# A change to a kernel

A Trainium2 kernel in Tile. Each change is traced through the code before it is run; then its result is given, and at the end why.

## The inputs

From the reference program:

~~~python
kernel_name = 'mk_perceiver_d1_seqx_r2_46bd22'
~~~

The reference program's inputs, by name, type and shape:

~~~text
x: float32 [16, 64, 2048]
ctx_4096: float32 [16, 1601, 2048]
L0_xattn_conv_w: float32 [1, 2, 7]
L0_xattn_bn_gamma: float32 [1]
L0_xattn_bn_beta: float32 [1]
L0_attn_wq: float32 [2048, 2048]
L0_attn_wk: float32 [2048, 512]
L0_attn_wv: float32 [2048, 512]
L0_attn_wo: float32 [2048, 2048]
L0_ffn_gate_w: float32 [8, 2048]
L0_ffn_base_w: float32 [2048, 2048]
L0_ffn_base_b: float32 [2048]
L0_ffn_lora_A: float32 [8, 16, 2048]
L0_ffn_lora_B: float32 [8, 2048, 16]
~~~

## The kernel

This version passes the check below. Parts that the changes do not touch are left out, as marked.

~~~python
from contextlib import ExitStack
import numpy as np
import concourse.bass as bass
import concourse.tile as tile
from concourse import mybir
from concourse._compat import with_exitstack
F32 = mybir.dt.float32
F32R = mybir.dt.float32r
U8 = mybir.dt.uint8
F8 = mybir.dt.float8e4
AF = mybir.ActivationFunctionType
ALU = mybir.AluOpType
AX = mybir.AxisListType
P = 128
B, S, D = 16, 64, 2048
T = B * S
NC = D // P
CTX = 1601
K_TOP = 38
# ... lines 20 to 22 left out
E, R = 8, 16
HALF = T // 2
HB = B // 2
CK = 4
REST = CTX - S
CUT = 53
G = 4
SIGNED = 1, 2, 2, 2
# ... lines 31 to 44 stand in the diff
GONE = float(np.finfo(np.float32).min)
PAD = -3.0e38
C_ID, C_COS, C_SIN, C_MASK, C_ONE, C_SHIFT = 0, 128, 192, 256, 320, 321
N_SHIFT = 390
N_CONST = C_SHIFT + N_SHIFT
def constants():
    c = np.zeros((P, N_CONST), np.float32)
    c[:, C_ID:C_ID + P] = np.eye(P, dtype=np.float32)
    freqs = np.float32(1.0) / np.float32(10000.0) ** (
        np.arange(0, HD, 2, dtype=np.float32) / np.float32(HD))
    ang = np.outer(np.arange(S, dtype=np.float32), freqs.astype(np.float32)).astype(np.float32)
    c[:, C_COS:C_COS + S] = np.tile(np.cos(ang).T, (4, 1))
    sin = np.sin(ang).T
    c[:, C_SIN:C_SIN + S] = np.concatenate([-sin, sin, -sin, sin])
    q = np.arange(P)[:, None] % S
    c[:, C_MASK:C_MASK + S] = np.where(np.arange(S)[None, :] > q, np.float32(-1e30), np.float32(0))
    c[:, C_ONE] = 1.0
# ... lines 62 to 85 stand in the diff
    psj = ctx.enter_context(tc.tile_pool(name="psj", bufs=4, space=PSUM))
    psa = ctx.enter_context(tc.tile_pool(name="psa", bufs=4, space=PSUM))
    dram = ctx.enter_context(tc.tile_pool(name="dram", bufs=1, space=bass.MemoryType.DRAM))
    def bank(name):
        return psa.tile([P, 512], F32, tag="psa", name=name)
    def jbank(name):
        return psj.tile([P, 512], F32, tag="psj", name=name)
    mean_w = const.tile([P, P], F32, name="mean_w")
# ... lines 94 to 98 left out
    csb = const.tile([P, C_SHIFT], F32, name="csb")
    nc.scalar.dma_start(out=csb, in_=cst[:, :C_SHIFT])
    ident = csb[:, C_ID:C_ID + P]
# ... lines 102 to 107 left out
    mean0 = const.tile([P, T], F32, name="mean0")
    mean1 = const.tile([P, HALF], F32, name="mean1")
    rstds = const.tile([P, 2, HALF], F32, name="rstds")
    rs = const.tile([P, 2], F32, name="rs")
# ... lines 112 to 116 left out
    def less_mean(k):
        x = X[0][k]
        pd = bank(f"pd_{k}")
        nc.tensor.matmul(pd, ident, x, start=True, stop=False)
        nc.tensor.matmul(pd, minus, mean0[:, :HALF], start=False, stop=True)
        nc.scalar.copy(x, pd)
    def crucial_any(ap, pooled):
        for b in range(B):
# ... lines 125 to 134 left out
                last = ap.tile([P, 72], F32, tag="last", name=f"any_last_{b}_{k}")
# ... lines 136 to 139 left out
            mk = ap.tile([P, NC, S], U8, tag="mk", name=f"any_mk_{b}", bufs=1)
# ... lines 141 to 152 left out
    def pool_features(f, mk, x, out, eng=nc.vector):
        nc.vector.tensor_tensor(f, mk, x, ALU.mult)
        yield
        for side in range(2):
            for what, op in enumerate((ALU.max, ALU.add)):
                nc.vector.tensor_reduce(out[:, what, side], f, AX.X, op)
                yield
            if side == 0:
                for i in range(0, f.shape[1], 4):
                    part = slice(i, min(i + 4, f.shape[1]))
                    eng.tensor_tensor(f[:, part], x[:, part], f[:, part], ALU.subtract)
                    yield
    def pool_batch(f, mk, x, out, nm):
# ... lines 166 to 177 stand in the diff
        for i in range(0, NC, NC // 2):
            ks = slice(i, i + NC // 2)
            rest = jbank(f"prest_{nm}_{i}").rearrange("p (k c) -> p k c", c=S)
            nc.tensor.matmul(rest, ident, x[:, ks], start=True, stop=False)
            nc.tensor.matmul(rest, minus, f[:, ks], start=False, stop=True)
            yield
            nc.vector.tensor_reduce(out[:, 0, 1, ks], rest, AX.X, ALU.max)
    def crucial(cp, pooled, over, bands, convolve, prefetch, after):
        columns = tc.tile_pool(name="columns", bufs=1)
        close = columns.__exit__
        columns = columns.__enter__()
        group = {}
        def column_tile(nm):
            return columns.tile([P, REST], F32, tag="ctx", name=nm, bufs=CTX_BUFS)
        def load(g):
            b, k = divmod(g * G, NC)
            cs = [column_tile(f"ctx{g}_{i}") for i in range(G)]
            for i in range(G):
                nc.sync.dma_start(out=cs[i], in_=cT[b, (k + i) * P:(k + i + 1) * P, S:])
            group[g] = {"c": cs}
        icst = cp.tile([P, N_IDX], F32, name="icst")
        nc.scalar.dma_start(out=icst, in_=idx)
        quarter = cp.tile([P, P], F8, name="quarter")
        nc.vector.tensor_scalar(quarter, ident, 0.25, None, ALU.mult, saturate=False)
        enc = cp.tile([P, B * NC], F32, name="enc")
# ... lines 203 to 208 stand in the diff
            nc.sync.dma_start(
                out=x.rearrange("p b k c -> p b (k c)"),
                in_=xr_d[j * n:(j + 1) * n, :].rearrange("(b p k) c -> p b (k c)", p=P, k=NC))
        def ln1(j):
            load_x(j)
            yield from [None] * LATER
            x = pairs[j]
            cols = slice(2 * j * S, 2 * (j + 1) * S)
            rs = rstds.rearrange("p h t -> p (h t)")[:, cols]
# ... lines 218 to 220 left out
            def two(name):
                return bank(name)[:, :2 * S]
            pm = two(f"pm0_{j}")
            for k in range(NC):
                nc.tensor.matmul(pm.rearrange("p (b s) -> p b s", b=2), mean_w, x[:, :, k, :],
                                 start=(k == 0), stop=(k == NC - 1))
                if k % 4 == 3:
# ... lines 228 to 248 stand in the diff
                part = x[:, :, c * CK:(c + 1) * CK, :]
                eng.tensor_tensor(part, part, per_block(rs), ALU.mult)
                yield
        def negated(dst, p, tmp, eng):
            eng.tensor_scalar(tmp, p, 0.0, 1.0 - BELOW, ALU.is_lt, ALU.mult)
            eng.tensor_scalar(tmp, tmp, -1.0, None, ALU.add)
            eng.tensor_tensor(dst, p, tmp, ALU.mult)
        def start_batch(b):
# ... lines 257 to 259 left out
            top = q["top"] = cp.tile([P, NC, 2, 8], F32, tag="top", name=f"top_{b}", bufs=4)
# ... lines 261 to 268 left out
        def signs(out, c, bias, n=REST):
            nc.scalar.activation(junk[:, :n], c, AF.Sign, bias=bias, scale=BELOW, accum_out=out)
        def counts(out, cs, ps, nm):
            n = len(cs)
            pc = bank(f"pc_{nm}")[:, :n * CUT].rearrange("p (i c) -> p i c", i=n)
            for i in range(0, n, 2):
                y = cp.tile([P, 2, REST + 3], F8, tag="cmp", name=f"cmp_{nm}_{i}", bufs=CMP_BUFS)
                both = range(min(2, n - i))
# ... lines 277 to 321 left out
        def picked(m, top, n, nm):
            shape = list(top.shape)
            v = [cp.tile(shape[:2], F32, tag=f"pv{i}_{shape[1]}", name=f"pv{i}_{nm}", bufs=1)
                 for i in range(3)]
            eq, pr = (cp.tile(shape, F32, tag=f"pick{i}_{shape[1]}", name=f"pick{i}_{nm}", bufs=1)
                      for i in range(2))
            nc.vector.tensor_tensor(eq, icst[:, I_1:I_1 + n].unsqueeze(1).to_broadcast(shape),
                                    m.unsqueeze(2).to_broadcast(shape), ALU.is_equal)
            nc.vector.tensor_tensor(pr, eq, top, ALU.mult)
            nc.vector.tensor_reduce(v[0], pr, AX.X, ALU.add)
            nc.vector.tensor_scalar(v[2], m, 0.0, BIG, ALU.is_equal, ALU.mult)
            nc.vector.tensor_tensor(v[0], v[0], v[2], ALU.add)
            nc.vector.tensor_tensor(pr[:, :, 1:], eq[:, :, :n - 1], top[:, :, 1:], ALU.mult)
            nc.vector.tensor_reduce(v[1], pr[:, :, 1:], AX.X, ALU.add)
            return v[0], v[1]
        def end_batch(b):
            q = batch.pop(b)
            s1, s2, n3 = q["s1"], q["s2"], q["n3"]
            eng = nc.gpsimd if b < B - 1 else nc.vector
# ... lines 341 to 350 left out
            th, nxt = picked(m, q["top"][:, :, 0, :], 8, f"{b}")
# ... lines 352 to 358 left out
            if b == B - 1:
                while not go:
                    yield
                nc.vector.tensor_scalar(th_, th, go[0], None, ALU.add)
            else:
                nc.vector.tensor_copy(th_, th)
            mk = cp.tile([P, NC, S], U8, tag="mk", name=f"mk_{b}", bufs=2)
            nc.vector.tensor_tensor(mk, q["cand"], th_.unsqueeze(2).to_broadcast([P, NC, S]),
                                    ALU.is_ge)
            nc.scalar.dma_start(out=m_rows(b), in_=mk)
# ... lines 369 to 440 stand in the diff
                nc.vector.max(out=top[:, j, 0, :8], in_=c[j][:, :S])
                nc.vector.match_replace(out=left, in_to_replace=top[:, j, 0, :8],
                                        in_values=c[j][:, :S], imm_value=GONE)
                nc.vector.max(out=top[:, j, 0, 8:], in_=left)
                negated(top[:, j, 1, :], top[:, j, 0, :], neg[:, j], nc.vector)
            w, cond, other = (t([P, J], nm) for nm in ("w", "cond", "other"))
# ... lines 447 to 466 stand in the diff
                for j in range(J):
# ... lines 468 to 474 stand in the diff
                        nc.vector.tensor_scalar(dst[:, each], nv[:, each], w[:, each], limit,
                                                ALU.add, op)
                if r:
                    for j in range(J):
                        nc.vector.tensor_scalar(alt[:, j], opts[j][:, :, :r], other[:, j:j + 1],
                                                None, ALU.mult)
                    for j in range(J):
                        nc.vector.scalar_tensor_tensor(
                            nxt[:, j], opts[j][:, :, step:], cond[:, j:j + 1], alt[:, j],
# ... lines 484 to 522 stand in the diff
            for _ in range(steps):
                if next(gen, True) is True:
                    return True
            return False
        def urgent(gen):
            while True:
                with tc.high_priority(offset=HURRY):
                    if next(gen, True) is True:
                        return
                yield
        def pooling():
            for b in range(B):
# ... lines 535 to 556 stand in the diff
        for _ in start_batch(0):
            pass
        for g in range(AHEAD):
            load(g)
        norms[0] = ln1(0)
        starting = None
        for g in range(groups + 2):
# ... lines 564 to 582 left out
            for j in list(norms):
                if advance(norms[j], PN):
                    del norms[j]
                    normal.add(j)
# ... lines 587 to 612 stand in the diff
    def staged(nm, dt):
        return [pools[0].tile([P, n, HALF], dt, tag=f"stage{i}", name=f"{nm}_s{i}")
                for i, n in enumerate((NC // 2, NC // 4, NC // 4))]
    def in_stage(nm, dt):
        return [t[:, k, :] for t in staged(nm, dt) for k in range(t.shape[1])]
    with tc.tile_pool(name="gate", bufs=1, side="right") as gp:
        pooled = gp.tile([P, 2, 2, NC, B], F32, name="pooled")
        over = gp.tile([P, 1], F32, name="over")
        nc.vector.memset(over, 0.0)
        band = gp.tile([P, 2, 3 * P], F32, name="band")
# ... lines 623 to 625 left out
        part = gp.tile([P, 2], F32, name="part")
# ... lines 627 to 631 left out
        def bands():
            for ch in range(2):
                for t in range(7):
                    yield
                    shift = band_c[:, t:t + 3 * P]
                    w = wsb[:, ch * 7 + t:ch * 7 + t + 1]
                    if t == 0:
                        nc.vector.tensor_scalar(band[:, ch, :], shift, w, None, ALU.mult)
                    else:
                        nc.vector.scalar_tensor_tensor(
# ... lines 642 to 661 stand in the diff
            for what in range(2):
                if what == 0:
                    nc.vector.tensor_reduce(part, z, AX.X, ALU.add)
                else:
                    for side in range(2):
                        nc.vector.tensor_scalar(g2[:, side, :], z[:, side, :],
                                                stat[:, 0, side:side + 1], None, ALU.subtract)
# ... lines 669 to 674 left out
            nc.scalar.activation(rs, stat[:, 1, :], AF.Sqrt, bias=eps)
            nc.vector.reciprocal(rs, rs)
            for side in range(2):
                g = g2[:, side, :]
                nc.vector.tensor_scalar(g, g, rs[:, side:side + 1], gab[:, 0:1],
                                        ALU.mult, ALU.mult)
                nc.vector.tensor_scalar(g, g, gab[:, 1:2], 0.0, ALU.add, ALU.max)
# ... lines 682 to 736 stand in the diff
    tp = ctx.enter_context(tc.tile_pool(name="tp", bufs=2))
    def split(hi, lo, src):
        nc.scalar.copy(hi, src)
        nc.vector.tensor_tensor(lo, src, hi.bitcast(F32), ALU.subtract)
    def weights(src, nm, after=None):
        raw = wp.tile([P, 512], F32, tag="raw", name=f"w_{nm}", bufs=4)
        if after is not None:
            nc.vector.tensor_copy(raw[:, :1], after)
        nc.sync.dma_start(out=raw, in_=src)
        hi = wp.tile([P, 512], F32R, tag="hi", name=f"wh_{nm}", bufs=4)
        lo = wp.tile([P, 512], F32R, tag="lo", name=f"wl_{nm}")
# ... lines 748 to 756 left out
    def project(wsrc, xs, nm, last=True, order=""):
        out = jbank(f"pp_{nm}")
        w = {}
        for n, step in enumerate(ORDER[order]):
# ... lines 761 to 763 left out
            hi, lo = w[c]
# ... lines 765 to 775 left out
    def mixed(h, k, acc):
        u = tp.tile([P, HALF], F32, tag="ta", name=f"u_{h}_{k}")
        mk = masks[h][:, :, k, :]
        u3 = u.rearrange("p (b s) -> p b s", s=S)
        if h == 0 and k % 3 == 0:
            g1, g0 = (gate[:, s, k, :HB].unsqueeze(2).to_broadcast([P, HB, S]) for s in range(2))
            nc.vector.tensor_tensor(u3, mk, g1, ALU.mult)
            nc.vector.tensor_tensor(u3, u3, g0, ALU.add)
        else:
            for b in range(HB):
                g1, g0 = (gate[:, s, k, h * HB + b:h * HB + b + 1] for s in range(2))
                if b < 4:
                    nc.scalar.activation(u3[:, b], mk[:, b], AF.Identity, bias=g0, scale=g1)
                else:
                    nc.vector.tensor_scalar(u3[:, b], mk[:, b], g1, g0, ALU.mult, ALU.add)
        x = X[h][k]
        (nc.vector if h or k < 3 or k % 2 else nc.gpsimd).tensor_tensor(u, u, rstds[:, h, :], ALU.mult)
        nc.vector.scalar_tensor_tensor(x, u, 1.0, x, ALU.add, ALU.mult)
        nc.sync.dma_start(out=y_d[h][k], in_=x)
        sq = tp.tile([P, HALF], F32, tag="tb", name=f"sq1_{h}_{k}")
        nc.scalar.activation(sq, x, AF.Square)
        for sums, v in zip(acc, (sq, x)):
            if k == 0:
                nc.gpsimd.tensor_copy(sums, v)
            else:
                nc.gpsimd.tensor_tensor(sums, sums, v, ALU.add)
    def moments(h, pm, pv):
        rstd = rstds[:, h, :]
        nc.scalar.copy(mean1, pm)
        t = tp.tile([P, HALF], F32, tag="ta", name=f"m2_{h}")
        nc.vector.tensor_tensor(t, mean1, mean1, ALU.mult)
        nc.vector.tensor_tensor(t, pv, t, ALU.subtract)
        nc.scalar.activation(t, t, AF.Sqrt, bias=eps)
        nc.vector.reciprocal(rstd, t)
    def normed(h, i, k, x, low_d):
        t = tp.tile([P, HALF], F32, tag="ta", name=f"xn{h}_{k}")
        lo = tp.tile([P, HALF], F32R, tag="tb", name=f"xl{h}_{k}")
        nc.vector.tensor_tensor(t, x, mean1, ALU.subtract)
        nc.vector.tensor_tensor(t, t, rstds[:, h, :], ALU.mult)
        hi = slot(i, k, f"xh{h}", F32R)
# ... lines 816 to 823 left out
    def rotated(p, nm, dst=None):
# ... lines 825 to 832 left out
        dst = t if dst is None else dst
        nc.vector.tensor_tensor(dst, t, sw, ALU.add)
        return dst
    def keys_values0():
        pk = [bank(f"pk0_{m}") for m in range(4)]
        pv = [jbank(f"pv0_{m}") for m in range(2)]
        pm, ps = jbank("pm1_0"), jbank("ps0")
        acc = [tp.tile([P, HALF], F32, tag="sc", name="acc0")]
        cols = [slice(m * P, (m + 1) * P) for m in range(4)]
        passes = (0, 0), (1, 0), (0, 1)
        ws = {}
        def both(k):
            late = rs[:, :1] if k < 2 else None
            ws[k] = weights(wk[k], f"k0_{k}", late), weights(wv[k], f"v0_{k}", late)
        both(0)
        for k in range(NC):
            mixed(0, k, acc)
            x = HI[0][k], LO[:, k, :]
            split(*x, X[0][k])
            if k + 1 < NC:
                both(k + 1)
            w, wv_ = ws.pop(k)
            for i in range(2):
                nc.tensor.matmul(pm, mean_r, x[i], start=(k + i == 0), stop=(k == NC - 1 and i == 1))
# ... lines 857 to 878 left out
        nc.scalar.activation(by, by, AF.Sqrt, bias=eps)
        nc.vector.reciprocal(by, by)
        diag = tp.tile([P, 4, P], F32, tag="ph", name="diag")
# ... lines 882 to 891 left out
        KV = kvp.tile([P, 2, 4, HALF], F32, tag="kv", name="KV0")
        V, KT = KV[:, 0], KV[:, 1]
# ... lines 894 to 911 left out
    def keys_values(h, xs):
        KV = kvp.tile([P, 2, 4, HALF], F32, tag="kv", name=f"KV{h}")
        V, KT = KV[:, 0], KV[:, 1]
        for nm, src in (("k", wk), ("v", wv)):
# ... lines 916 to 988 left out
        def transpose(y, e):
            nm = f"{h}_{kp}_{y}_{e}"
            if e == 0:
                chances[y] = tp.tile([P, 2, HB, P], F32R, tag="pt", name=f"pt{h}_{kp}_{y}", bufs=1)
            sc = scores.pop((y, e))
            for b0 in range(0, HB, 4):
                ph = tp.tile([P, 4, 2, S], F32R, tag="ph", name=f"ph_{nm}_{b0}")
                split(ph[:, :, 0, :], ph[:, :, 1, :], sc[:, b0:b0 + 4])
                ppt = bank(f"ppt_{nm}_{b0}").rearrange("p (b n) -> p b n", n=P)
                for b in range(4):
                    nc.tensor.matmul(ppt[:, b, :], ph[:, b].rearrange("p x s -> p (x s)"),
                                     ident_r, start=True, stop=True)
                nc.scalar.copy(chances[y][:, e, b0:b0 + 4, :], ppt)
# ... lines 1002 to 1046 left out
        nc.tensor.matmul(pm, mean_w, acc, start=True, stop=True)
        nc.scalar.copy(mean1, pm)
        acc = tp.tile([P, HALF], F32, tag="sc", name=f"acc4_{h}")
# ... lines 1050 to 1057 left out
        pv = bank(f"pv3_{h}")
        nc.tensor.matmul(pv, mean_w, acc, start=True, stop=True)
        nc.scalar.activation(rstd, pv, AF.Sqrt, bias=eps)
# ... lines 1061 to 1067 left out
    raw = tp.tile([P, NC, E], F32, tag="ta", name="gw_raw")
    nc.scalar.dma_start(out=raw, in_=gw.rearrange("p (k e) -> p k e", e=E))
    split(GW[:, :, 0], GW[:, :, 1], raw)
    def experts(h, xs):
        NT = HALF // P
        pg = bank(f"pg{h}")
        for part in range(2):
# ... lines 1075 to 1089 left out
        two = tp.tile([P, NT, 8], F32, name=f"two{h}", tag="two", bufs=1)
# ... lines 1091 to 1119 left out
        both = tp.tile([P, 2, HALF], F32R, tag="pt", name=f"parts{h}", bufs=1)
# ... lines 1121 to 1123 left out
    def ffn(h, xs, low):
        cols = slice(h * HALF, (h + 1) * HALF)
# ... lines 1126 to 1141 left out
    masks = M, tp.tile([P, HB, NC, S], U8, tag="pt", name="M1", bufs=1)
    meanwhile = []
    def between(n):
        for _ in range(n):
            if meanwhile and next(meanwhile[0], True) is True:
                meanwhile.pop(0)
    def second_half():
        sums = [tp.tile([P, HALF], F32, tag="sc", name=f"acc1_{i}") for i in range(2)]
        for k in range(NC):
            x = X[1][k]
            nc.gpsimd.tensor_tensor(x, x, mean0[:, HALF:], ALU.subtract)
            mixed(1, k, sums)
            yield
        pq, pm = bank("pq1_1"), bank("pm1_1")
        nc.tensor.matmul(pq, mean_w, sums[0], start=True, stop=True)
        nc.tensor.matmul(pm, mean_w, sums[1], start=True, stop=True)
        moments(1, pm, pq)
        for k in range(NC):
            yield
            HI[1].append(normed(1, 1, k, X[1][k], l_d[0]))
    meanwhile.append(second_half())
    V, KT = keys_values0()
    QS, KS, VS = (t.rearrange("p k t -> p (k t)") for t in staged("QKV", F32R))
    QS = QS.rearrange("p (e y b r s) -> p e y b r s", e=2, y=2, b=HB, r=2)
    KS = KS.rearrange("p (e b x s) -> p e b x s", e=2, b=HB, x=2)
    VS = VS.rearrange("p (b x n) -> p b x n", b=HB, x=2)
    for h in range(2):
        if h:
            lower(l_d[0])
            V, KT = keys_values(1, (HI[1], LO))
# ... lines 1172 to 1175 left out
    for h in range(2):
# ... lines 1177 to 1180 left out
        acc = tp.tile([P, HALF], F32, tag="sc", name=f"acc3_{h}")
# ... lines 1182 to 1189 left out
def blocks(w):
    k, m = w.shape
    return w.reshape(k // P, P, m // P, P).transpose(2, 1, 0, 3).reshape(m // P, P, k)
def rotary(w, reps):
    v = w.reshape(D, KP, 2, reps, HD // 2, 2)
    return v.transpose(0, 1, 3, 2, 5, 4).reshape(D, NKV * reps * HD)
def kernel(x, ctx_4096, L0_xattn_conv_w, L0_xattn_bn_gamma, L0_xattn_bn_beta, L0_attn_wq,
           L0_attn_wk, L0_attn_wv, L0_attn_wo, L0_ffn_gate_w, L0_ffn_base_w, L0_ffn_base_b,
           L0_ffn_lora_A, L0_ffn_lora_B):
# ... lines 1199 to 1206 stand in the diff
        "cst": constants(),
        "cw": a(L0_xattn_conv_w).reshape(1, 14),
        "gamma": a(L0_xattn_bn_gamma).reshape(1, 1),
        "beta": a(L0_xattn_bn_beta).reshape(1, 1),
# ... lines 1211 to 1216 stand in the diff
        "wo": blocks(a(L0_attn_wo).reshape(KP, 2, REPS, HD, D).transpose(0, 2, 1, 3, 4)
                     .reshape(D, D)),
        "gw": a(L0_ffn_gate_w).reshape(E, NC, P).transpose(2, 1, 0).reshape(P, NC * E),
        "bw": blocks(a(L0_ffn_base_w).T),
        "bb": a(L0_ffn_base_b).reshape(NC, P).T,
        "la": blocks(a(L0_ffn_lora_A).reshape(E * R, D).T)[0],
        "lb": a(L0_ffn_lora_B).transpose(0, 2, 1).reshape(E * R, D),
# ... lines 1224 to 1226 left out
    for name, v in ins.items():
        arrays[f"in_{name}_dram"] = v = np.ascontiguousarray(v)
        args.append(nc.dram_tensor(f"in_{name}_dram", v.shape, mybir.dt.from_np(v.dtype),
                                   kind="ExternalInput").ap())
    args.append(nc.dram_tensor("out_0_dram", (D, T), F32, kind="ExternalOutput").ap())
# ... lines 1232 to 1235 left out
~~~

## The check

Each version is built for the chip and then run in the instruction-level simulator with its race detector on. The run must end, and the outputs must be finite and agree with the reference within bounds. A version can fail by a data race, a semaphore race, a deadlock, NaN or inf, wrong values, a read of memory that it has not written, or a refusal by the build. The simulator fills memory that was never written with NaN and refuses most reads of bytes that still belong to an earlier tile. Tile gives a tile its slot at its first write; tiles of one tag take their slots in the order in which the code first writes them, while other ready work may be reordered; a deadlock over slots is found when the kernel is built.

## Change 1, to the kernel above

~~~diff
--- before.py
+++ after.py
@@ -31,14 +31,16 @@
 CMP_BUFS = 2
 SM = 2
 LATER = 6
-PATIENCE = 8
 PN, PA = 3, 3
-CTX_BUFS = 17
+CTX_BUFS = 16
 AHEAD = 2
-SEARCHED = (0, 6, 2), (6, 11, 2), (11, 16, 2)
+J = 3
 B_Q, B_O = 2, 3
+ON_POOL = 5
+VB = 8
+ROUND = 1.5 * 2.0 ** 23
 HURRY = 500
-ON_ACT = 740, 1000
+ON_ACT = 1000
 BELOW = 1.0 - 2.0 ** -24
 EPS = 1e-5
 BIG = float(np.finfo(np.float32).max)
@@ -62,24 +64,23 @@
     p = np.arange(P)
     c[p, C_SHIFT + p + 131] = 1.0
     return c
-I_1, I_P, I_MUL, I_ADD, I_KB, I_ROW = 0, 16, 18, 34, 50, 50 + B * NC
-N_IDX = I_ROW + B * NC
+I_1, I_P, I_TO, I_MUL, I_ADD, I_KB = 0, 16, 17, 17 + 2 * J, 33 + 2 * J, 49 + 2 * J
+N_IDX = I_KB + B * NC
 def numbers():
     c = np.zeros((P, N_IDX), np.float32)
     c[:, I_1:I_1 + 16] = np.arange(1, 17)
     p = np.arange(P)[:, None]
     c[:, I_P:I_P + 1] = p
-    c[:, I_P + 1:I_P + 2] = B * P * NC + p
+    spare = (B * NC + np.arange(J)) * P + p
+    c[:, I_TO:I_MUL] = np.concatenate([p * NC - spare, spare], 1)
     signed = np.arange(NC) % G < np.repeat(SIGNED, G)
     c[:, I_MUL:I_MUL + NC] = np.where(signed, 1 / 8, 1)
     c[:, I_ADD:I_ADD + NC] = np.where(signed, REST / 8, 0)
-    n = np.arange(B * NC)[None, :]
-    c[:, I_KB:I_KB + B * NC] = n + 1
-    c[:, I_ROW:] = (n // NC * P + p) * NC + n % NC - (B * P * NC + p)
+    c[:, I_KB:] = np.arange(1, B * NC + 1)
     return c
 @with_exitstack
 def block_kernel(ctx: ExitStack, tc: tile.TileContext, xT, cT, cst, cw, gamma, beta,
-                 idx, cc, xr_d, wq, wk, wv, wo, gw, bw, bb, la, lb, outT):
+                 idx, cc, xr_d, xg, wq, wk, wv, wo, gw, bw, bb, la, lb, outT):
     nc = tc.nc
     PSUM = bass.MemoryType.PSUM
     const = ctx.enter_context(tc.tile_pool(name="const", bufs=1))
@@ -166,12 +167,12 @@
         nc.vector.tensor_tensor(f, mk, x, ALU.mult)
         yield
         nc.vector.tensor_reduce(out[:, 0, 0], f, AX.X, ALU.max)
-        sums = jbank(f"psum_{nm}").rearrange("p (i k c) -> p i k c", i=2, k=NC)
-        n = S // 4
+        sums = jbank(f"psum_{nm}")[:, :256].rearrange("p (i k c) -> p i k c", i=2, c=8)
+        n = S // 8
         for i, v in enumerate((f, x)):
-            for c in range(4):
+            for c in range(8):
                 nc.tensor.matmul(sums[:, i], ident, v[:, :, c * n:(c + 1) * n],
-                                 start=(c == 0), stop=(c == 3))
+                                 start=(c == 0), stop=(c == 7))
         yield
         nc.vector.tensor_reduce(out[:, 1], sums, AX.X, ALU.add)
         nc.vector.tensor_tensor(out[:, 1, 1], out[:, 1, 1], out[:, 1, 0], ALU.subtract)
@@ -203,6 +204,8 @@
         ids = icst[:, I_KB:I_KB + B * NC]
         junk = cp.tile([P, REST], mybir.dt.int8, name="junk")
         batch, pairs = {}, {}
+        twice = cp.tile([P, S], F32, name="twice")
+        nc.vector.tensor_tensor(twice, ident[:, :S], ident[:, S:], ALU.add)
         def load_x(j):
             x = pairs[j] = cp.tile([P, 2, NC, S], F32, tag="xp", name=f"xp{j}", bufs=2)
             n = 2 * P * NC
@@ -228,21 +231,29 @@
                     yield
             nc.scalar.copy(mean0[:, cols], pm)
             yield
-            pv = two(f"pv0_{j}")
+            sq = two(f"sq0_{j}")
             for c in range(NC // CK):
                 eng = nc.gpsimd if c % 2 else nc.vector
                 part = x[:, :, c * CK:(c + 1) * CK, :]
                 eng.tensor_tensor(part, part, per_block(mean0[:, cols]), ALU.subtract)
-                sq = cp.tile([P, 2, CK, S], F32, tag="sq", name=f"sq0_{j}_{c}", bufs=1)
-                nc.scalar.activation(sq, part, AF.Square)
-                for i in range(CK):
-                    nc.tensor.matmul(pv.rearrange("p (b s) -> p b s", b=2), mean_w, sq[:, :, i, :],
-                                     start=(c == 0 and i == 0),
-                                     stop=(c == NC // CK - 1 and i == CK - 1))
+                for k in range(c * CK, (c + 1) * CK):
+                    for b in range(2):
+                        nc.tensor.matmul(sq[b * S:(b + 1) * S, :S], x[:, b, k, :], x[:, b, k, :],
+                                         start=(k == 0), stop=(k == NC - 1))
                 yield
+            diag = cp.tile([P, S], F32, tag="diag", name=f"diag{j}", bufs=1)
+            nc.vector.tensor_tensor(diag, sq[:, :S], twice, ALU.mult)
+            pv = two(f"pv0_{j}")
+            for b in range(2):
+                rows = slice(b * S, (b + 1) * S)
+                nc.tensor.matmul(pv[:, rows], mean_w[rows], diag[rows], start=True, stop=True)
             std = cp.tile([P, 2 * S], F32, tag="std", name=f"std{j}", bufs=1)
             nc.scalar.activation(std, pv, AF.Sqrt, bias=eps)
             nc.vector.reciprocal(rs, std)
+            for i, v in enumerate((mean0[:, cols], rs)):
+                nc.scalar.dma_start(
+                    out=st_d[2 * j * NC:2 * (j + 1) * NC, i, :].rearrange("(b k) s -> k b s", k=NC),
+                    in_=v[:NC].rearrange("p (b s) -> p b s", b=2))
             yield
             for c in range(NC // CK):
                 eng = nc.gpsimd if c % 2 else nc.vector
@@ -369,72 +380,47 @@
             yield
             f = cp.tile([P, NC, S], F32, tag="f", name=f"f_{b}", bufs=1)
             yield from pool_batch(f, mk, pairs[b // 2][:, b % 2], pooled[:, :, :, :, b], b)
-        def rest_of(unit):
-            b0, b1, J = SEARCHED[unit]
-            nb = b1 - b0
-            n = nb * NC
-            pause = [None] * (PATIENCE if b1 < B else 1)
-            cols = slice(b0 * NC, b1 * NC)
+        def scaled(side):
+            return 1.0 / (K_TOP, S - K_TOP)[side]
+        def search_again():
             def t(shape, nm, dt=F32):
-                return cp.tile(shape, dt, tag=f"r_{nm}", name=f"r_{nm}_{b0}", bufs=1)
-            e8 = t([P, 8], "e8")
-            nc.vector.max(out=e8, in_=enc[:, cols])
+                return cp.tile(shape, dt, tag=f"r_{nm}", name=f"r_{nm}", bufs=1)
+            e8, some = t([P, 8], "e8"), t([P, J], "some")
+            nc.vector.max(out=e8, in_=enc)
+            row, rowf = t([P, J, 3], "row", mybir.dt.int32), t([P, J, 4], "rowf")
+            n, at, bf, to = (rowf[:, :, i] for i in range(4))
+            nc.vector.tensor_scalar(n, e8[:, :J], -1.0, 0.0, ALU.add, ALU.max)
+            nc.vector.tensor_scalar(at, n, float(P), icst[:, I_P:I_P + 1], ALU.mult, ALU.add)
+            nc.vector.tensor_copy(row[:, :, :2], rowf[:, :, :2])
+            c = [t([P, CTX], f"c{j}") for j in range(J)]
+            xr, st = t([P, J, S], "xr"), t([P, J, 2, S], "st")
+            def gather(out, src, j, i):
+                nc.gpsimd.indirect_dma_start(
+                    out=out, out_offset=None, in_=src,
+                    in_offset=bass.IndirectOffsetOnAxis(ap=row[:, j, i:i + 1], axis=0))
+            for j in range(J):
+                gather(c[j], cT.rearrange("b l c -> (b l) c"), j, 1)
+            for j in range(J):
+                gather(xr[:, j], xg, j, 1)
+                gather(st[:, j].rearrange("p i s -> p (i s)"), st_d.rearrange("n i s -> n (i s)"),
+                       j, 0)
+            after(c[J - 1])
+            zero = t([P, 1], "zero")
+            nc.vector.tensor_scalar(zero, row[:, J - 1, 1:2], 0.0, None, ALU.mult)
+            go.append(zero)
+            e_, eq, keep = t([P, J], "e"), t([P, J, B * NC], "eq"), t([P, B * NC], "keep")
+            nc.vector.tensor_scalar(e_, e8[:, :J], zero, None, ALU.add)
             nc.vector.tensor_tensor(over, over, e8[:, J:J + 1], ALU.max)
-            eq = t([P, J, nb, NC], "eq")
-            row, rowf = t([P, J, 3], "row", mybir.dt.int32), t([P, J, 3], "rowf")
-            c = [t([P, CTX], f"c{j}") for j in range(J)]
-            xr = t([P, J, S], "xr")
-            tmp = t([P, n], "tmp")
-            for j in range(J):
-                e = e8[:, j:j + 1]
-                nc.vector.tensor_scalar(rowf[:, j, 0:1], e, -1.0, 0.0, ALU.add, ALU.max)
-                nc.vector.tensor_scalar(rowf[:, j, 0:1], rowf[:, j, 0:1], float(P),
-                                        icst[:, I_P:I_P + 1], ALU.mult, ALU.add)
-            nc.vector.tensor_copy(row[:, :, 0], rowf[:, :, 0])
-            for j in range(J):
-                at = bass.IndirectOffsetOnAxis(ap=row[:, j, 0:1], axis=0)
-                nc.gpsimd.indirect_dma_start(
-                    out=c[j], out_offset=None,
-                    in_=cT.rearrange("b l c -> (b l) c"), in_offset=at)
-            if b1 == B:
-                after(c[J - 1])
-                zero = t([P, 1], "zero")
-                nc.vector.tensor_scalar(zero, row[:, J - 1, 0:1], 0.0, None, ALU.mult)
-                go.append(zero)
-            for j in range(J):
-                ej = eq[:, j].rearrange("p b k -> p (b k)")
-                nc.vector.tensor_scalar(ej, ids[:, cols], e8[:, j:j + 1], None, ALU.is_equal)
-                nc.vector.tensor_tensor(tmp, ej, icst[:, I_ROW + b0 * NC:I_ROW + b1 * NC],
-                                        ALU.mult)
-                nc.vector.tensor_reduce(rowf[:, j, 1:2], tmp, AX.X, ALU.add)
-                nc.vector.tensor_scalar(rowf[:, j, 1:2], rowf[:, j, 1:2],
-                                        icst[:, I_P + 1:I_P + 2], None, ALU.add)
-            nc.vector.tensor_scalar(rowf[:, :, 2], rowf[:, :, 1], float(-b0 * P * NC), None, ALU.add)
-            nc.vector.tensor_copy(row[:, :, 1:], rowf[:, :, 1:])
-            for j in range(J):
-                nc.gpsimd.indirect_dma_start(
-                    out=xr[:, j, :], out_offset=None, in_=xr_d,
-                    in_offset=bass.IndirectOffsetOnAxis(ap=row[:, j, 1:2], axis=0))
-            eb = t([P, J, nb], "eb")
-            nc.vector.tensor_reduce(eb, eq, AX.X, ALU.add)
+            nc.vector.tensor_scalar(some, e8[:, :J], 0.0, None, ALU.is_gt)
+            nc.vector.tensor_scalar(bf, n, 1.0 / NC, (1.0 - NC) / (2 * NC), ALU.mult, ALU.add)
+            nc.vector.tensor_scalar(bf, bf, ROUND, None, ALU.add)
+            nc.vector.tensor_scalar(bf, bf, -ROUND, None, ALU.add)
+            nc.vector.scalar_tensor_tensor(to, bf, float((P - 1) * NC), n, ALU.mult, ALU.add)
+            nc.vector.tensor_tensor(to, to, icst[:, I_TO:I_TO + J], ALU.add)
+            nc.vector.tensor_tensor(to, to, some, ALU.mult)
+            nc.vector.tensor_tensor(to, to, icst[:, I_TO + J:I_MUL], ALU.add)
+            nc.vector.tensor_copy(row[:, :, 2], to)
             yield
-            def normalize():
-                mine = t([P, nb, S], "wide")
-                st = t([P, J, 2, S], "st")
-                tc_ = slice(b0 * S, b1 * S)
-                for j in range(J):
-                    for i, src in enumerate(
-                            (mean0[:, tc_], rstds.rearrange("p h t -> p (h t)")[:, tc_])):
-                        nc.vector.tensor_tensor(
-                            mine, src.rearrange("p (b s) -> p b s", s=S),
-                            eb[:, j].unsqueeze(2).to_broadcast([P, nb, S]), ALU.mult)
-                        nc.vector.tensor_reduce(st[:, j, i], mine.rearrange("p b s -> p s b"),
-                                                AX.X, ALU.add)
-                    yield
-                nc.vector.tensor_tensor(xr, xr, st[:, :, 0], ALU.subtract)
-                nc.vector.tensor_tensor(xr, xr, st[:, :, 1], ALU.mult)
-            normal_ = normalize()
-            yield from pause
             top = t([P, J, 2, 16], "top")
             left, neg = t([P, S], "left"), t([P, J, 16], "neg")
             for j in range(J):
@@ -447,20 +433,17 @@
             na, nv = t([P, J], "na"), t([P, J], "nv")
             nc.vector.memset(w, 0.0)
             opts = [top[:, j, :, :15] for j in range(J)]
-            on_act = ON_ACT[b1 == B]
-            cut = S + on_act
+            cut = S + ON_ACT
             for step in (8, 4, 2, 1):
-                yield from pause
-                if step < 8:
-                    next(normal_, None)
+                yield
                 r = step - 1
                 if r:
                     nxt, alt = t([P, J, 2, r], f"opt{step}"), t([P, J, 2, r], f"alt{step}")
                 for j in range(J):
                     p, each = opts[j][:, :, r:step], slice(j, j + 1)
-                    y = cp.tile([P, REST], F8, tag="cmp", name=f"r_y_{b0}_{step}_{j}",
+                    y = cp.tile([P, REST], F8, tag="cmp", name=f"r_y_{step}_{j}",
                                 bufs=CMP_BUFS)
-                    signs(na[:, each], c[j][:, S:cut], p[:, 1, :], on_act)
+                    signs(na[:, each], c[j][:, S:cut], p[:, 1, :], ON_ACT)
                     nc.vector.tensor_scalar(y[:, :CTX - cut], c[j][:, cut:], p[:, 0, :], None,
                                             ALU.is_gt, op1=ALU.add, accum_out=nv[:, each],
                                             saturate=False)
@@ -468,7 +451,7 @@
                     each = slice(j, j + 1)
                     nc.vector.scalar_tensor_tensor(nv[:, each], na[:, each], 0.5, nv[:, each],
                                                    ALU.mult, ALU.add)
-                limit = K_TOP - step - on_act / 2
+                limit = K_TOP - step - ON_ACT / 2
                 for dst, op in ((other, ALU.is_gt), (cond, ALU.is_le)):
                     for j in range(J):
                         each = slice(j, j + 1)
@@ -484,39 +467,54 @@
                             ALU.mult, ALU.add)
                     opts = [nxt[:, j] for j in range(J)]
                 nc.vector.scalar_tensor_tensor(w, cond, float(step), w, ALU.mult, ALU.add)
-            while not finished.issuperset(range(b0, b1)):
-                yield
-            th, nx = picked(w, top[:, :, 0, :], 16, f"r{b0}")
+            th, nx = picked(w, top[:, :, 0, :], 16, "again")
             mk = t([P, J, S], "mk", U8)
+            puts = []
             for j in range(J):
                 nc.vector.tensor_scalar(mk[:, j], c[j][:, :S], th[:, j:j + 1], None, ALU.is_ge)
-                nc.gpsimd.indirect_dma_start(
-                    out=m_d[unit], out_offset=bass.IndirectOffsetOnAxis(ap=row[:, j, 2:3], axis=0),
+                put = nc.gpsimd.indirect_dma_start(
+                    out=m_d, out_offset=bass.IndirectOffsetOnAxis(ap=row[:, j, 2:3], axis=0),
                     in_=mk[:, j, :], in_offset=None)
+                for other_ in puts:
+                    tc.declare_no_dep(put.ins, other_.ins, reason="other rows")
+                puts.append(put)
+            load_masks(kept[0], 0, nc.gpsimd)
+            nc.vector.tensor_scalar(zero, kept[0][:, 0, 0, :1], 0.0, None, ALU.mult)
+            nc.scalar.activation(mean0[:, HALF:], mean0[:, HALF:], AF.Identity, bias=zero)
             yield
-            f, vals = t([P, J, S], "f"), t([P, 2, 2, J], "vals")
-            for _ in pool_features(f, mk, xr, vals):
-                pass
-            part = pooled[:, :, :, :, b0:b1].rearrange("p a s k b -> p (a s) b k")
-            here = t([P, 4, nb, NC], "wide")
-            for j in range(J):
-                yield
-                v4 = vals[:, :, :, j].rearrange("p a s -> p (a s)")
-                nc.vector.tensor_tensor(
-                    here.rearrange("p a b k -> p a (b k)"),
-                    eq[:, j].rearrange("p b k -> p (b k)").unsqueeze(1).to_broadcast([P, 4, n]),
-                    v4.unsqueeze(2).to_broadcast([P, 4, n]), ALU.mult)
-                nc.vector.tensor_scalar(eq[:, j], eq[:, j], 0.0, None, ALU.is_equal)
-                nc.vector.tensor_tensor(part, part, eq[:, j].unsqueeze(1).to_broadcast(
-                    [P, 4, nb, NC]), ALU.mult)
-                nc.vector.tensor_tensor(part, part, here, ALU.add)
-            bad, some = t([P, J], "bad"), t([P, J], "some")
+            bad = t([P, J], "bad")
             nc.vector.tensor_tensor(bad, th, nx, ALU.is_equal)
             nc.vector.scalar_tensor_tensor(bad, w, 15.0, bad, ALU.is_equal, ALU.max)
-            nc.vector.tensor_reduce(some, eb, AX.X, ALU.add)
             nc.vector.tensor_tensor(bad, bad, some, ALU.mult)
             for j in range(J):
                 nc.vector.tensor_tensor(over, over, bad[:, j:j + 1], ALU.max)
+            f, vals = t([P, J, S], "f"), t([P, 2, 2, J], "vals")
+            nc.vector.tensor_tensor(xr, xr, st[:, :, 0], ALU.subtract)
+            nc.vector.tensor_tensor(xr, xr, st[:, :, 1], ALU.mult)
+            for _ in pool_features(f, mk, xr, vals):
+                pass
+            for side in range(2):
+                v = vals[:, 1, side]
+                nc.vector.tensor_scalar(v, v, scaled(side), None, ALU.mult)
+            while B - 1 not in finished:
+                yield
+            for j in range(J):
+                nc.vector.tensor_scalar(eq[:, j], ids, e_[:, j:j + 1], None, ALU.is_equal)
+            nc.vector.tensor_scalar(keep, enc, zero, None, ALU.is_equal)
+            for what in range(2):
+                for side in range(2):
+                    part = pooled[:, what, side].rearrange("p k b -> p b k")
+                    nc.vector.scalar_tensor_tensor(
+                        part, part, scaled(side) if what else 1.0,
+                        keep.rearrange("p (b k) -> p b k", k=NC), ALU.mult, ALU.mult)
+            for what in range(2):
+                for side in range(2):
+                    part = pooled[:, what, side].rearrange("p k b -> p b k")
+                    for j in range(J):
+                        nc.vector.scalar_tensor_tensor(
+                            part, eq[:, j].rearrange("p (b k) -> p b k", k=NC),
+                            vals[:, what, side, j:j + 1], part, ALU.mult, ALU.add)
+                convolve(what)
         groups, per = B * NC // G, NC // G
         aside = []
         def advance(gen, steps=1):
@@ -535,22 +533,18 @@
                 while b not in ended or b // 2 not in normal:
                     yield
                 steps = end_batch(b)
-                if b == B - 1:
-                    steps = urgent(steps)
-                next(steps)
-                yield
-                next(steps)
+                for _ in range(2):
+                    with tc.high_priority(offset=HURRY if b == B - 1 else 0):
+                        next(steps)
+                    yield
                 flagged.add(b)
                 yield from steps
                 finished.add(b)
                 yield
         def searches():
-            for unit, (_, b1, _) in enumerate(SEARCHED):
-                while b1 - 1 not in flagged or b1 == B and B not in flagged:
-                    yield
-                yield from rest_of(unit) if b1 < B else urgent(rest_of(unit))
-                if unit == len(SEARCHED) - 2:
-                    convolve(0, b1)
+            while B not in flagged:
+                yield
+            yield from urgent(search_again())
         ended, normal, flagged, finished = (set() for _ in range(4))
         norms, go = {}, []
         aside += [pooling(), searches(), bands]
@@ -587,26 +581,37 @@
             for gen in list(aside):
                 if advance(gen, PA):
                     aside.remove(gen)
+        psum = jbank("wsum")
+        total = [cp.tile([P, 512], F32, name=f"total{i}") for i in range(2)]
+        for n in range(0, 2 * NC, 3):
+            raw = column_tile(f"raw_{n}")
+            for i in range(n, min(n + 3, 2 * NC)):
+                k, v = i // 2, raw[:, (i - n) * 512:(i - n + 1) * 512]
+                nc.sync.dma_start(out=v, in_=(wk, wv)[i % 2][k])
+                if i % 2 and k < VB:
+                    nc.tensor.matmul(psum, ident, v, start=(k == 0), stop=(k == VB - 1))
+                    continue
+                eng, t = ((nc.gpsimd, nc.vector)[i % 2], total[i % 2])
+                if i < 2:
+                    eng.tensor_copy(t, v)
+                else:
+                    eng.tensor_tensor(t, psum if i == 2 * VB + 1 else t, v, ALU.add)
         close(None, None, None)
-        prefetch()
+        prefetch(*total)
         flagged.add(B)
         while aside:
             for gen in list(aside):
                 if advance(gen):
                     aside.remove(gen)
-    m_d = [dram.tile([(B - b0) * P * NC + P, S], U8, name=f"m_d{b0}") for b0, _, _ in SEARCHED]
+    m_d = dram.tile([B * P * NC + J * P, S], U8, name="m_d")
+    st_d = dram.tile([B * NC, 2, S], F32, name="st_d")
     def m_rows(b):
-        u = max(i for i, unit in enumerate(SEARCHED) if unit[0] <= b)
-        b -= SEARCHED[u][0]
-        return m_d[u][b * P * NC:(b + 1) * P * NC, :].rearrange("(p k) c -> p k c", k=NC)
-    def load_masks(dst, h):
-        for u, (b0, b1, _) in enumerate(SEARCHED):
-            lo, hi = max(b0, h * HB), min(b1, (h + 1) * HB)
-            if lo < hi:
-                nc.sync.dma_start(
-                    out=dst[:, lo - h * HB:hi - h * HB].rearrange("p b k c -> p b (k c)"),
-                    in_=m_d[u][(lo - b0) * P * NC:(hi - b0) * P * NC, :].rearrange(
-                        "(b p k) c -> p b (k c)", p=P, k=NC))
+        return m_d[b * P * NC:(b + 1) * P * NC, :].rearrange("(p k) c -> p k c", k=NC)
+    def load_masks(dst, h, eng=nc.sync):
+        eng.dma_start(
+            out=dst.rearrange("p b k c -> p b (k c)"),
+            in_=m_d[h * HB * P * NC:(h + 1) * HB * P * NC, :].rearrange(
+                "(b p k) c -> p b (k c)", p=P, k=NC))
     pools = []
     def slot(i, k, nm, dt):
         return (pools[0] if i else spool).tile([P, HALF], dt, tag=f"s{i}_{k}", name=f"{nm}_{k}")
@@ -642,20 +647,13 @@
                             band[:, ch, :], shift, w, band[:, ch, :], ALU.mult, ALU.add)
         pz = bank("pz")
         pz4 = pz.rearrange("p (s k b) -> p s k b", s=2, k=NC)
-        def convolve(b0, b1):
-            v = pooled[:, :, :, :, b0:b1]
-            for side, n in ((0, K_TOP), (1, S - K_TOP)):
-                nc.vector.tensor_scalar(v[:, 1, side], v[:, 1, side], 1.0 / S, S / n,
-                                        ALU.mult, ALU.mult)
-            out = pz4[:, :, :, b0:b1]
-            for ch in range(2):
-                nc.tensor.matmul(out, band[:, ch, P:2 * P], v[:, ch],
-                                 start=(ch == 0), stop=False)
-            for ch in range(2):
-                nc.tensor.matmul(out[:, :, :NC - 1], band[:, ch, :P], v[:, ch, :, 1:],
-                                 start=False, stop=False)
-                nc.tensor.matmul(out[:, :, 1:], band[:, ch, 2 * P:], v[:, ch, :, :NC - 1],
-                                 start=False, stop=(ch == 1))
+        def convolve(what):
+            v = pooled[:, what]
+            nc.tensor.matmul(pz4, band[:, what, P:2 * P], v, start=(what == 0), stop=False)
+            nc.tensor.matmul(pz4[:, :, :NC - 1], band[:, what, :P], v[:, :, 1:],
+                             start=False, stop=False)
+            nc.tensor.matmul(pz4[:, :, 1:], band[:, what, 2 * P:], v[:, :, :NC - 1],
+                             start=False, stop=(what == 1))
         def gates():
             g2 = gate.rearrange("p s k b -> p s (k b)")
             z = pz.rearrange("p (s n) -> p s n", s=2)
@@ -682,55 +680,48 @@
             nc.scalar.activation(g2, g2, AF.Sigmoid)
             nc.vector.tensor_tensor(gate[:, 0], gate[:, 0], gate[:, 1], ALU.subtract)
         X, kept = [], []
-        def prefetch():
+        def prefetch(*both):
             pools.append(ctx.enter_context(tc.tile_pool(name="big", bufs=1)))
             pools.append(ctx.enter_context(tc.tile_pool(name="kvp", bufs=1)))
             X.extend((in_stage("X0", F32), [slot(1, k, "X1", F32) for k in range(NC)]))
-            both = pools[1].tile([P, 4 * P * NC // 2], F32, tag="kv", name="kept")
-            M = both[:, :2048].bitcast(U8).rearrange("p (b k c) -> p b k c", b=HB, k=NC)
-            sums = both[:, 2048:3072].rearrange("p (i n) -> p i n", i=2)
-            kept.extend((M, sums, both))
-            load_half(0, range(NC // 2))
+            tile_ = pools[1].tile([P, 4 * P * NC // 2], F32, tag="kv", name="kept")
+            M = tile_[:, :2048].bitcast(U8).rearrange("p (b k c) -> p b k c", b=HB, k=NC)
+            sums = tile_[:, 2048:3072].rearrange("p (i n) -> p i n", i=2)
+            kept.extend((M, sums))
+            for i in range(2):
+                nc.scalar.copy(sums[:, i], both[i])
         def load_half(h, ks):
             for k in ks:
                 nc.sync.dma_start(out=X[h][k], in_=xT[k * P:(k + 1) * P,
                                                      h * HALF:(h + 1) * HALF])
         def after(c):
-            _, sums, both = kept
-            for v in (both[:, :3072].rearrange("p (i n) -> p i n", i=6),):
-                nc.vector.tensor_copy(
-                    v[:, :, :1], c[:, :1].unsqueeze(1).to_broadcast([P, v.shape[1], 1]))
-            for n, v in enumerate(X[0][NC // 2:] + X[1]):
+            for n, v in enumerate(X[0] + X[1]):
                 (nc.gpsimd if n % 2 else nc.vector).tensor_copy(v[:, :1], c[:, :1])
-            load_half(0, range(NC // 2, NC))
-            load_masks(kept[0], 0)
-            for i, w in enumerate((wk, wv)):
-                for k in range(NC):
-                    raw = X[1][k]
-                    nc.sync.dma_start(out=raw, in_=w[k])
-                    if k == 0:
-                        nc.gpsimd.tensor_copy(sums[:, i], raw)
-                    else:
-                        nc.gpsimd.tensor_tensor(sums[:, i], sums[:, i], raw, ALU.add)
+            load_half(0, range(NC))
             load_half(1, range(NC))
+            for k in range(NC - ON_POOL):
+                less_mean(k)
+            for k in range(NC - ON_POOL, NC):
+                nc.gpsimd.tensor_tensor(X[0][k], X[0][k], mean0[:, :HALF], ALU.subtract)
         with tc.tile_pool(name="count", bufs=1, side="right") as cp:
             crucial(cp, pooled, over, bands(), convolve, prefetch, after)
-        (big, kvp), (M, wsum, _) = pools, kept
-        for k in range(NC):
-            less_mean(k)
-        pany = bank("pany")
-        nc.tensor.matmul(pany[:1, :1], over, csb[:, C_ONE:C_ONE + 1], start=True, stop=True)
-        some = gp.tile([1, 1], mybir.dt.int32, name="some")
-        nc.vector.tensor_copy(some, pany[:1, :1])
-        last = SEARCHED[-1][0]
-        again = nc.values_load(some, min_val=0, max_val=P)
+        (big, kvp), (M, wsum) = pools, kept
+        with tc.high_priority(offset=2 * HURRY):
+            pany = bank("pany")
+            nc.tensor.matmul(pany[:1, :1], over, csb[:, C_ONE:C_ONE + 1], start=True, stop=True)
+            some = gp.tile([1, 1], mybir.dt.int32, name="some")
+            nc.vector.tensor_copy(some, pany[:1, :1])
+            again = nc.values_load(some, min_val=0, max_val=P)
         with tc.If(again > 0):
             with tc.tile_pool(name="again", bufs=2) as ap:
                 crucial_any(ap, pooled)
             load_masks(M, 0)
-            convolve(0, last)
+            for side, n in enumerate((K_TOP, S - K_TOP)):
+                v = pooled[:, 1, side]
+                nc.vector.tensor_scalar(v, v, 1.0 / n, None, ALU.mult)
+            for what in range(2):
+                convolve(what)
         with tc.high_priority(offset=2 * HURRY):
-            convolve(last, B)
             gates()
     spool = ctx.enter_context(tc.tile_pool(name="spool", bufs=1))
     wp = ctx.enter_context(tc.tile_pool(name="wp", bufs=3))
@@ -1199,8 +1190,8 @@
     import concourse.bacc as bacc
     from concourse.bass_utils import run_bass_kernel_spmd
     a = np.asarray
-    rows = np.zeros((B * D + P, S), np.float32)
-    rows[:B * D] = a(x).reshape(B, S, NC, P).transpose(0, 3, 2, 1).reshape(B * D, S)
+    x4 = a(x).reshape(B, S, NC, P)
+    rows, cols = (x4.transpose(0, *o, 1).reshape(B * D, S) for o in ((3, 2), (2, 3)))
     ins = {
         "xT": a(x).reshape(T, D).T,
         "cT": a(ctx_4096).transpose(0, 2, 1),
@@ -1211,6 +1202,7 @@
         "idx": numbers(),
         "cc": a(ctx_4096)[:, :S, :].reshape(B, S, NC, P).transpose(0, 3, 2, 1).reshape(B, P, NC * S),
         "xr": rows,
+        "xg": cols,
         "wq": blocks(rotary(a(L0_attn_wq), REPS)),
         "wk": rotary(a(L0_attn_wk), 1).reshape(NC, P, NKV * HD),
         "wv": a(L0_attn_wv).reshape(NC, P, NKV * HD),
~~~

### Trace

1. Hunks in order.
- Constants: CTX_BUFS 17 to 16, J = 3 and one search in place of three units.
- `numbers()`: new columns I_TO; I_MUL, I_ADD, I_KB shift.
- `pool_batch`: the sums take 256 columns of one psj bank.
- `twice` is added. `ln1` takes its variance from Gram matmuls into bank `sq0`, then `diag`, then bank `pv0`, and stores to `st_d`.
- `rest_of` becomes `search_again`: gathers from cT, `xg` and `st_d`, scatters to one `m_d` with `declare_no_dep`, a mask load, and `convolve(what)`.
- `pooling`/`searches` change their gating.
- The weight sum moves into column tiles, bank `wsum` and `total0/1`.
- `prefetch`, `after`, `convolve` and the fallback change. The host adds `xg`.

2. Are the index columns consistent? I_TO = 17 and I_MUL = 23 leave six columns, and `np.concatenate([p * NC - spare, spare], 1)` is 3 + 3. I_ADD = 39, I_KB = 55 and N_IDX = 311. These agree.

3. `pool_batch`: `[:, :256]` with i=2, c=8 gives k=16. Eight slices of n = 8 columns cover S = 64. The c=0 matmul has start, and c=7 has stop. Group i=1 begins after group i=0 has ended, in disjoint columns. Its start clears bits and leaves data, so the reduce reads good sums.

4. `ln1`, Gram part: `sq[b * S:(b + 1) * S, :S]` with `x[:, b, k, :]` as both operands. K = 128, M = 64, N = 64. For k=0 both b=0 and b=1 carry start, and both groups stay open until k=15. Do they clear each other? b=0 writes quadrants 0 and 1, b=1 quadrants 2 and 3, and the Trainium skill (PSUM) makes the zero region per bank and quadrant. These are also different column tiles, which may share a bank on disjoint partitions. The accumulation is sound.

5. `twice` is `ident[:, :S] + ident[:, S:]`, which is 1 where p % 64 equals the column. `diag` therefore keeps sum of x squared for token p. Values are right: summing over 64 rows with `mean_w` gives the variance on every output partition.

6. `ln1`, second part: `nc.tensor.matmul(pv[:, rows], mean_w[rows], diag[rows], start=True, stop=True)` for b in 0, 1. At b=0 the operands start at partition 0 with K = 64, so row groups 0 and 1. At b=1 they start at partition 64, so row groups 2 and 3. The outputs are `pv[:, 0:64]` and `pv[:, 64:128]`, both on all 128 partitions of one bank `pv0_j`. Are the two writes ordered? Both are TensorE instructions on one queue, issued back to back. The Trainium skill (TensorE matmul and the clock gate) says matmuls in different row groups run concurrently, starting about 4 ns apart. The PSUM page says different row tiles may not access one bank at the same time, and that software must order them. Disjoint columns do not help, because the collision is by bank and quadrant. Between the two matmuls the code has no instruction or wait. Tile gives queue order only within TensorE, which does not cover row tiles. This is a bank conflict, met first at j=0 and repeated for all eight pairs. Values in the simulator may still be right, since the second start clears bits only.

7. Statistics store: `v[:NC]` is 16 partitions of identical values, viewed [16, 2, 64]. The destination `(b k) s -> k b s` of 32 rows is [16, 2, 64]. Rows 0..31 for j=0 and 224..255 for j=7 fill all 256 rows before any gather.

8. Search indices. n = e - 1, and `at` = n*128 + p addresses cT row b*2048 + k*128 + p. `xg` is transposed (b, k, p, s), so the same index fits. `bf` is round(n/16 - 15/32): for n=0 it rounds -0.469 to 0, for n=15 it rounds 0.469 to 0, for n=255 it rounds 15.469 to 15. `to` = b*2032 + n = b*2048 + k, plus p*16. Unused entries go to row (256 + j)*128 + p, at most 33151, inside 33152 rows. The three scatters never meet, so `declare_no_dep` drops no real dependency.

9. `searches()` now waits for B in `flagged` only, no longer for B - 1. Could `enc` lack batch 15? Flagging takes two advances plus the resume, PA = 3 per trip, and a batch has about nine yields against twelve advances per four groups. The lines adding to `ended` are left out, so this is likely covered but not closed.

10. Could the mask write of batch 15 follow the scatters, now that `finished` is waited for later? `go` is filled on the search's first advance; `end_batch(15)` passes `while not go` on the next round and issues its DMA. The scatters come on the sixth advance, and the DRAM tile orders them. The order is kept.

11. Weight sums: n = 0, 3, ..., 30, and three 512-wide parts use 1536 of 1537 columns. i=0 copies on GpSimd. i=1 starts `psum`, and i=15 is its last matmul. i=17 equals 2 * VB + 1, so `total[1]` is first written from `psum` plus v on VectorE. GpSimd takes only even i, hence never PSUM. `total0` and `total1` have no tag but have different names, so they are likely distinct in a bufs=1 pool.

12. `convolve(what)`: what=0 starts with all 512 columns of `pz`, and what=1 only accumulates. The fallback starts anew. `zero` is rewritten from mask bytes times 0, so it stays 0. `keep` and `eq` replace searched entries before each convolve.

13. Space: removed are one column (6148 B), `sq` (2048), `wide` (1536) and the I_ROW columns. Added are one more `c` (6404), `total` (4096), `eq`, `keep` and smaller ones. Net growth is a few KiB; the total cannot be formed from the printed lines.

14. Weighing: step 6 is a pair of writes from row tiles 0 and 64 into one bank with nothing ordering them, present in every run and early. Steps 9 and 13 are only possible troubles. The index arithmetic and the single search hold. The forecast is a PSUM bank conflict at `pv0_0`, with the doubt that the detector may accept TensorE queue order as enough.

Verdict before the run: it fails with a data race (chance of passing: 42 in 100).

### Result

The version failed with a data race.

~~~text
PsumBankConflict: PSUM bank conflict (core 0): PE WRITE(pv0_0_976) and the earlier PE WRITE(pv0_0_976) both use PSUM bank 4, partitions 0-31, and nothing orders them: the earlier instruction is PE instruction #919 and engine PE is only synchronized with PE instructions through #802. PSUM collision: two Tensor Engine matmuls from different row tiles (stationary operands at SBUF partitions 0 and 64, tiling mode 64x128) write the same PSUM bank quadrant (partitions 0-127 and 0-127) without ordering. The PE array runs different row tiles of one tiling mode concurrently; on trn2 this is NRT error 1004 (PSUM_COLLISION) at 4 or more fp32 columns per matmul and silently wrong sums at 1-2 columns.
Prior Instruction I-977 :  PE Matmult out=[dt.float32@pv0_0_976_set:[[512, 128], [1, 64]]] in=[dt.float32@diag0_974_set:[[64, 64], [1, 64]], dt.float32@mean_w_66_set:[[128, 64], [1, 128]]] start_tensor_calc=True stop_tensor_calc=True tile_size=(64, 128) tile_position=(0, 0) 
Current Instruction I-978 :  PE Matmult out=[dt.float32@pv0_0_976_set+64:[[512, 128], [1, 64]]] in=[dt.float32@diag0_974_set+4096:[[64, 64], [1, 64]], dt.float32@mean_w_66_set+8192:[[128, 64], [1, 128]]] start_tensor_calc=True stop_tensor_calc=True tile_size=(64, 128) tile_position=(64, 0)  update:S[PE_49]+=2
~~~

## Trying a fix

Step 6 of the trace found this fault. The message's I-977 and I-978 are its two `pv0_0` matmuls, with tile positions (0, 0) and (64, 0), tiling mode 64x128, in PSUM bank 4. One product over all 128 rows removes the second row tile.

~~~diff
--- before.py
+++ after.py
@@ -205,6 +205,4 @@
         junk = cp.tile([P, REST], mybir.dt.int8, name="junk")
         batch, pairs = {}, {}
-        twice = cp.tile([P, S], F32, name="twice")
-        nc.vector.tensor_tensor(twice, ident[:, :S], ident[:, S:], ALU.add)
         def load_x(j):
             x = pairs[j] = cp.tile([P, 2, NC, S], F32, tag="xp", name=f"xp{j}", bufs=2)
@@ -242,10 +240,10 @@
                                          start=(k == 0), stop=(k == NC - 1))
                 yield
-            diag = cp.tile([P, S], F32, tag="diag", name=f"diag{j}", bufs=1)
-            nc.vector.tensor_tensor(diag, sq[:, :S], twice, ALU.mult)
+            diag = cp.tile([P, 2 * S], F32, tag="diag", name=f"diag{j}", bufs=1)
+            for b in range(2):
+                own = slice(b * S, (b + 1) * S)
+                nc.vector.tensor_tensor(diag[:, own], sq[:, :S], ident[:, own], ALU.mult)
             pv = two(f"pv0_{j}")
-            for b in range(2):
-                rows = slice(b * S, (b + 1) * S)
-                nc.tensor.matmul(pv[:, rows], mean_w[rows], diag[rows], start=True, stop=True)
+            nc.tensor.matmul(pv, mean_w, diag, start=True, stop=True)
             std = cp.tile([P, 2 * S], F32, tag="std", name=f"std{j}", bufs=1)
             nc.scalar.activation(std, pv, AF.Sqrt, bias=eps)
~~~

`ident[:, own]` is 1 only where the partition is b * S plus the column, so `diag` is diagonal over both batches and one matmul with K = 128 gives each token its own variance. No second row tile touches `pv0_j`. `diag` grows by 256 bytes per partition and `twice` frees 256, so the space total stands. The risk is a later fault that this early stop hid, above all the search's gate on `flagged`, the scatters or the left-out lines. Chance of passing: 66 in 100.

The patched version passed the check.

The run confirms the cure: with one K = 128 matmul per pair the conflict is gone, and the outputs agree with the reference, though the patched version was not run on a chip. No extra order is added, and the Gram variance stays. The patch gives up only the split into two K = 64 matmuls and takes two multiplies for `diag` in place of one. Dropping `twice` was not tested alone.

## Why change 1 failed

The rule is on the Trainium skill's PSUM page: different row tiles may not write one PSUM bank and quadrant at the same time, and software has to order them. Before the change, `ln1` passed the whole `mean_w` and all 128 partitions of the squares to every matmul into `pv`, so one row tile did all the writes and queue order was enough. That page measured error 1004 for such writes at 4 or more fp32 columns; these have 64, so the same error is to be expected on a chip.

The trace in hindsight. Step 6 decided it. Step 4 rightly cleared the `sq` pair, whose outputs lie in different quadrants; the patched version keeps those matmuls and passes. The index sums of step 8 recount correctly, up to row 33151 of 33152. Step 14's doubt, that the detector "may accept TensorE queue order", is settled: it does not across row tiles. Step 9 rests on left-out lines and an estimated yield count, step 11's distinct `total` tiles are an inference from their names, and step 13's total was not formed. The patched version's pass shows that none of them makes a run fail the check. It does not confirm the yield count of step 9.

To carry over. When a matmul is split along its contraction partitions, check whether the pieces start at different SBUF partitions and write one PSUM bank quadrant. Queue order on TensorE does not order row tiles of one tiling mode there, and disjoint columns do not help.
